# A change to a kernel

A Trainium2 kernel in raw Bass. Each change is traced through the code before it is run; then its result is given, and at the end why.

## The inputs

From the reference program:

~~~python
kernel_name = 'mk_decoder_postln_d1_seqx_r8_4bc967'
~~~

The reference program's inputs, by name, type and shape:

~~~text
x: float32 [32, 64, 512]
ctx_4096: float32 [32, 64, 512]
L0_xattn_Wq: float32 [512, 64]
L0_xattn_Wk: float32 [512, 64]
L0_xattn_Wv: float32 [512, 64]
L0_xattn_Wo: float32 [64, 512]
L0_xattn_bo: float32 [64]
L0_xattn_g: float32 [1, 64, 1]
L0_ffn_w_gate: float32 [1376, 512]
L0_ffn_w_up: float32 [1376, 512]
L0_ffn_w_down: float32 [512, 1376]
~~~

## The kernel

This version passes the check below. Parts that the changes do not touch are left out, as marked.

~~~python
import itertools
import math
from contextlib import ExitStack
import concourse.bass as bass
from concourse import mybir
from concourse.bass import ds
ALU = mybir.AluOpType
ACT = mybir.ActivationFunctionType
F32 = mybir.dt.float32
BF16 = mybir.dt.bfloat16
FP8 = mybir.dt.float8e4
I32 = mybir.dt.int32
X = mybir.AxisListType.X
P = 128
class Chain:
    def __init__(self, eng, sem, wait_alone):
        self.eng, self.sem, self.wait_alone, self.count = eng, sem, wait_alone, 0
        self.before_loop = 0
    def link(self, ins, alone=False):
        self.count = self.count + 1
        ins.then_inc(self.sem, 1)
        if alone:
            self.wait_alone(self.eng, self.sem, self.before_loop + self.count)
        else:
            self.eng.wait_ge(self.sem, self.before_loop + self.count)
    def enter(self, i, per_turn):
        self.before_loop = i * per_turn + self.count
        self.per_turn, self.at_entry, self.count = per_turn, self.count, 0
    def leave(self, turns):
        assert self.count == self.per_turn, (self.count, self.per_turn)
        self.count = self.at_entry + turns * self.per_turn
        self.before_loop = 0
class Semaphores:
    pass
def decoder_kernel(nc, x, ctx_in, Wq, Wk, Wv, Wo, bo, g, w_gate, w_up, w_down, out):
    B, C, L = x.shape
    HID, DIM = Wq.shape
    DH = DIM
    HEADS = HID // DH
    FFN = w_gate.shape[0]
    GRP = 32
    T = B * C // P
    NJ = HID // P
    NT = L // P
    KT = L // P
    FT = (FFN + P - 1) // P
    FR = FFN - (FT - 1) * P
    GX, GH = L // GRP, FFN // GRP
    CH = [(0, 15 * GRP), (15 * GRP, 14 * GRP), (29 * GRP, 14 * GRP)]
    NC = len(CH)
    SCALE = float(DH) ** -0.5
    TINY = 2.0 ** math.floor(math.log2(1e-30))
    LG = L // 4
    CL = 8
    CHUNKS = LG // CL
    with ExitStack() as stack:
        def sb(name, shape, dt=F32):
            return stack.enter_context(nc.sbuf_tensor(name, shape, dt))
        def sem(name):
            return stack.enter_context(nc.semaphore(name))
        bank = [stack.enter_context(nc.psum_tensor(f"bank{i}", [P, 512], F32)) for i in range(8)]
        xt = sb("xt", [P, T, L])
        ident = sb("ident", [P, P])
        ident_bf = sb("ident_bf", [P, P], BF16)
        wg_area = sb("wg_area", [P, KT * FFN // 2])
        wgT = wg_area[:].bitcast(BF16).rearrange("p (k f) -> p k f", k=KT)
        wuT = sb("wuT", [P, KT, FFN], BF16)
        wdT = sb("wdT", [P, FT, L], BF16)
        WqT = sb("WqT", [P, 2, HID])
        WkT = sb("WkT", [P, 2, HID])
        Bs = sb("Bs", [P, NJ, P])
        bo_all = sb("bo_all", [P, C])
        g8 = sb("g8", [P, 1])
        minus_half = sb("minus_half", [P, 4])
        st6 = sb("st6", [P, 6])
        mv = sb("mv", [P, 2])
        carrier = sb("carrier", [1, 16], I32)
        eps_tile = sb("eps_tile", [P, 1])
        vare = sb("vare", [P, 1])
        rstd = sb("rstd", [P, 1])
        AREA = 29264
        big = sb("big", [P, AREA])
        off = 0
        def cut(n):
            nonlocal off
            off += n
            assert off <= AREA
            return big[:, off - n:off]
# ... lines 89 to 104 left out
        wqn = wg_area[:, 0:NJ * 3 * C].rearrange("p (t c) -> p t c", t=NJ)
        wkn = wg_area[:, NJ * 3 * C:NJ * 6 * C].rearrange("p (t c) -> p t c", t=NJ)
        wvn = wg_area[:, NJ * 6 * C:NJ * 7 * C].rearrange("p (t c) -> p t c", t=NJ)
        won = wg_area[0:C, NJ * 7 * C:NJ * 7 * C + HID]
        woT = wg_area[:, NJ * 7 * C + HID:NJ * 8 * C + HID].rearrange("p (t c) -> p t c", t=NJ)
        off = 0
        EK = cut(2 * NJ * L).rearrange("p (b j n) -> p b j n", b=2, j=NJ)
        EQ = cut(2 * NT * HID).rearrange("p (b i h) -> p b i h", b=2, i=NT)
        ET = cut(NT * HID).rearrange("p (i h) -> p i h", i=NT)
        PTs = cut(NJ * L).rearrange("p (j n) -> p j n", j=NJ)
        x1s = cut(L)
        ctxs = big[:, ctx_at:ctx_at + L]
        ctxT = cut(NT * P).rearrange("p (i c) -> p i c", i=NT)
        ATs = cut(HID)
        GTs = cut(NJ * C).rearrange("p (j o) -> p j o", j=NJ)
        Ysb = cut(NT * P).rearrange("p (i o) -> p i o", i=NT)
        Ysq = cut(NT * C).rearrange("p (i o) -> p i o", i=NT)
# ... lines 122 to 145 left out
        shift = cut(1)
        neg_mean = cut(1)
        zero = cut(1)
        s = Semaphores()
        s.consts = sem("consts")
        s.small_loaded = sem("small_loaded")
        s.w_scaled = sem("w_scaled")
        s.w_shifted = sem("w_shifted")
        s.w_clipped = sem("w_clipped")
        s.w_quantized = sem("w_quantized")
        s.w_transposed = sem("w_transposed")
        s.w_copied = sem("w_copied")
        s.proj_transposed = sem("proj_transposed")
        s.proj_copied = sem("proj_copied")
# ... lines 160 to 176 left out
        s.msg_ready = sem("msg_ready")
        s.msg_added = sem("msg_added")
        s.ln_var = sem("ln_var")
        s.ln_shift = sem("ln_shift")
        s.ln_rstd = sem("ln_rstd")
        s.x1_ready = sem("x1_ready")
        s.x1s_ready = sem("x1s_ready")
        s.ctx_loaded = sem("ctx_loaded")
        s.klog_ready = sem("klog_ready")
        s.qlog_ready = sem("qlog_ready")
        s.k_max_ready = sem("k_max_ready")
        s.k_exp_done = sem("k_exp_done")
        s.q_shifted = sem("q_shifted")
        s.q_exp_done = sem("q_exp_done")
        s.q_rec_ready = sem("q_rec_ready")
        s.p_ready = sem("p_ready")
# ... lines 193 to 206 left out
        s.y_normed = sem("y_normed")
# ... lines 208 to 211 left out
        s.x_shifted = sem("x_shifted")
# ... lines 213 to 233 left out
        DN = L // P
        GU = 2 * FT
        ITEMS = DN + GU
        EARLY = 6
        def w_part(h):
            return h // 2 % 2 if isinstance(h, int) and h < EARLY else 1
        def w_cols(h):
            return slice(L * w_part(h), L * w_part(h) + L)
        carriers = itertools.cycle(range(16))
        def wait_alone(dve, semaphore, value):
            dve.wait_ge(semaphore, value)
            if not isinstance(value, int):
                k = next(carriers)
                dve.memset(carrier[:, k:k + 1], 0)
        def x1_index(t):
            return 1 if isinstance(t, int) and t == 0 else 2 * t
        def x2_index(t):
            return 2 * T - 2 if isinstance(t, int) and t == T - 1 else 2 * t + 1
        def groups(a):
            return a.rearrange("p (g k) -> p g k", k=GRP)
        def spread(a, n):
            return a.unsqueeze(2).to_broadcast([a.shape[0], n, GRP])
        block = stack.enter_context(nc.Block())
        @block.sync
        def _(sp):
            sp.dma_start(wqn[:, :, C:2 * C], Wq.rearrange("(t p) c -> p t c", p=P)).then_inc(s.small_loaded, 16)
            sp.dma_start(wkn[:, :, C:2 * C], Wk.rearrange("(t p) c -> p t c", p=P)).then_inc(s.small_loaded, 16)
            sp.dma_start(wvn, Wv.rearrange("(t p) c -> p t c", p=P)).then_inc(s.small_loaded, 16)
            sp.dma_start(won, Wo).then_inc(s.small_loaded, 16)
            sp.dma_start(bo_all[:], bo.rearrange("(a c) -> a c", a=1).to_broadcast([P, C])).then_inc(s.small_loaded, 16)
            for h in range(2):
                sp.dma_start(g8[C * h:C * h + C, :], g.rearrange("a c b -> (a c) b")).then_inc(s.small_loaded, 16)
            def load_down(q):
                sp.dma_start(wst[:, q % 2], w_down[P * q:P * q + P, :]).then_inc(s.w_loaded[q % 2][0], 16)
            def load_gu(h, w, src):
                rows, cols = src.shape
                sp.dma_start(wst[0:rows, w, w_cols(h)], src).then_inc(s.w_loaded[w][w_part(h)], 16)
            for q in range(2):
                load_down(q)
            def load_x64(h):
                sp.dma_start(x64[C * h:C * h + C], x[:, :, L // 2 * h:L // 2 * (h + 1)].rearrange("b c l -> c b l")
                             ).then_inc(s.x_loaded, 16)
            def load_xq(j):
                sp.dma_start(xq[B * j:B * j + B], x[:, :, LG * j:LG * j + LG]).then_inc(s.x_loaded, 16)
            for q in range(2, DN):
                load_x64(q - 2)
                sp.wait_ge(s.w_clipped, q - 1)
                load_down(q)
            for h in range(EARLY + 2):
                if h < 4:
                    load_xq(h)
                    sp.wait_ge(s.w_clipped, DN - 1 + h % 2)
                else:
                    sp.wait_ge(s.w_clipped, DN + h - 3)
                load_gu(h, h % 2, (w_gate, w_up)[h % 2][P * (h // 2):P * (h // 2) + P, :])
            sp.dma_start(xt[:], x_tok).then_inc(s.xt_loaded, 16)
            with sp.Fori(EARLY // 2 + 1, FT - 1) as i:
                for w, src in enumerate((w_gate, w_up)):
                    sp.wait_ge(s.w_clipped, 2 * i + w + DN - 1)
                    load_gu(GU, w, src[ds(i * P, P), :])
            for w, src in enumerate((w_gate, w_up)):
                sp.wait_ge(s.w_clipped, ITEMS - 3 + w)
                load_gu(GU, w, src[(FT - 1) * P:FFN, :])
            sp.dma_start(ctxs, ctx_tok[0]).then_inc(s.ctx_loaded, 16)
            with sp.Fori(1, T) as t:
                sp.wait_ge(s.klog_ready, 8 * t)
                sp.wait_ge(s.ctxT_ready, t)
                sp.dma_start(ctxs, ctx_tok[t]).then_inc(s.ctx_loaded, 16)
            with sp.Fori(0, T) as t:
                sp.wait_ge(s.out_ready, t + 1)
                sp.dma_start(out_tok[t], xo).then_inc(s.out_stored, 16)
            sp.wait_ge(s.out_stored, 16 * T)
        @block.gpsimd
        def _(pool):
            ch = Chain(pool, s.pool_chain, wait_alone)
            ch.link(pool.memset(ident[:], 0.0))
            ch.link(pool.affine_select(out=ident[:], in_=ident[:], compare_op=ALU.not_equal, fill=1.0, base=0,
                                       pattern=[[-1, P]], channel_multiplier=1))
            pool.tensor_copy(ident_bf[:], ident[:]).then_inc(s.consts, 1)
            pool.memset(eps_tile[:], 1e-5).then_inc(s.consts, 1)
            pool.memset(xs_flat, 0.0).then_inc(s.consts, 1)
            pool.memset(pd_flat, 0.0).then_inc(s.consts, 1)
            pool.memset(minus_half[:], -0.5).then_inc(s.consts, 1)
            for w in (wqn, wkn):
                pool.memset(w[:, :, 0:C], 0.0).then_inc(s.consts, 1)
                pool.memset(w[:, :, 2 * C:3 * C], 0.0).then_inc(s.consts, 1)
            pool.wait_ge(s.small_loaded, 16 * 7)
            pool.tensor_scalar(g8[:], g8[:], float(C) ** 0.5, 1.0, ALU.mult, ALU.mult).then_inc(s.g8_ready, 1)
            def shift_w(q, slot, rows, cols):
                pool.wait_ge(s.w_scaled, q + 1)
                gr = (cols.stop - cols.start) // GRP
                src = groups(wst[0:rows, slot, cols])
                pool.tensor_tensor(src, src, spread(q_inv[0:rows, slot, 0:gr], gr),
                                   ALU.mult).then_inc(s.w_shifted, 1)
            def copy_q(c, k, first=False):
                if not first:
                    pool.wait_ge(s.msg_ready, 2 * c - 2)
                pool.tensor_copy(qs[:, k, :, 0].rearrange("p l c -> p c l"), xq[:, :, ds(CL * c, CL)]
                                 ).then_inc(s.qs_ready, 1)
            def norm_scores(c, k):
                pool.wait_ge(s.score_sums_ready, c + 1)
                pool.tensor_tensor(sc[:, k], sc[:, k], s_sum[:, k].unsqueeze(2).to_broadcast([P, CL, B]), ALU.mult
                                   ).then_inc(s.probs_ready, 1)
            for q in range(DN):
                shift_w(q, q % 2, P, slice(0, FFN))
            for h in range(EARLY):
                shift_w(DN + h, h % 2, P, w_cols(h))
            pool.wait_ge(s.x_loaded, 16 * 6)
            for c in range(2):
                copy_q(c, c, True)
# ... lines 344 to 349 left out
            for w in range(2):
                shift_w(ITEMS - 2 + w, w, FR, w_cols(GU))
            def ln_rsqrt(n):
                pool.wait_ge(s.ln_var, n + 1)
                ch.link(pool.tensor_tensor(vare[:], mv[:, 1:2], eps_tile[:], ALU.add))
                pool.tensor_tensor(rstd[:], vare[:], minus_half[:, 0:1], ALU.pow).then_inc(s.ln_rstd, 1)
            def norm_p(b, par):
                pool.wait_ge(s.q_rec_ready, b + 1)
                for i in range(NT):
                    e = EQ[:, par, i].rearrange("p (h d) -> p h d", d=DH)
                    r = qsum[:, par, HEADS * i:HEADS * (i + 1)].unsqueeze(2).to_broadcast([P, HEADS, DH])
                    pool.tensor_tensor(e, e, r, ALU.mult).then_inc(s.p_ready, 1)
            def shift_x(t):
                pool.wait_ge(s.x_scaled, t + 1)
                pool.tensor_tensor(groups(xy), groups(xt[:, t, :]), spread(xk[1], GX), ALU.mult
                                   ).then_inc(s.x_shifted, 1)
            def norm_y(b, par):
                y = Ysb[:, :, C * par:C * par + C]
                pool.wait_ge(s.y_biased, b + 1)
                pool.tensor_tensor(Ysq, y, y, ALU.mult).then_inc(s.y_squared, 1)
                pool.wait_ge(s.y_ss, b + 1)
                ch.link(pool.tensor_tensor(yrn, yss, minus_half[:], ALU.pow))
                pool.tensor_tensor(y, y, yrn.unsqueeze(2).to_broadcast([P, NT, C]), ALU.mult).then_inc(s.y_normed, 1)
            def slot(b, par, t, front=True, y=True):
                ahead = par == 0 and not (isinstance(t, int) and t == T - 1)
                if ahead:
                    ln_rsqrt(x1_index(t))
                if y:
                    norm_y(b - 1, 1 - par)
                if par == 1 and not (isinstance(t, int) and t == 0):
                    shift_x(t - 1)
                if ahead:
                    pool.wait_ge(s.qlog_ready, 8 * t + 8)
                    pool.wait_ge(s.x1_ready, t + 2)
                    pool.tensor_copy(x1s, xt[:, t + 1, :]).then_inc(s.x1s_ready, 1)
                if par == 0 and y:
                    ln_rsqrt(x2_index(t))
                if front:
                    norm_p(b + 1, 1 - par)
            ln_rsqrt(0)
            pool.wait_ge(s.x1_ready, 1)
            pool.tensor_copy(x1s, xt[:, 0, :]).then_inc(s.x1s_ready, 1)
            norm_p(0, 0)
            slot(0, 0, 0, y=False)
            slot(1, 1, 0)
            with pool.Fori(1, T - 1) as t:
                ch.enter(t - 1, 4)
                slot(2 * t, 0, t)
# ... lines 398 to 404 left out
            def ln_shift(t):
                n = 2 * T + t
                pool.wait_ge(s.ln_var, n + 1)
                pool.tensor_tensor(neg_mean, zero, mv[:, 0:1], ALU.subtract)
                ch.link(pool.tensor_tensor(vare[:], mv[:, 1:2], eps_tile[:], ALU.add))
                if not (isinstance(t, int) and t == 0):
                    pool.wait_ge(s.out_ready, t)
                ch.link(pool.tensor_tensor(rstd[:], vare[:], minus_half[:, 0:1], ALU.pow))
                pool.tensor_tensor(shift, neg_mean, rstd[:], ALU.mult).then_inc(s.ln_shift, 1)
            def scale_h(t):
                pool.wait_ge(s.h_inv_ready, t + 1)
                pool.tensor_tensor(groups(hy), groups(hh), spread(hk[1], GH), ALU.mult).then_inc(s.hy_ready, 1)
# ... lines 417 to 428 left out
        def _(dve):
            ch = Chain(dve, s.dve_chain, wait_alone)
            def group_scales(src, amax, inv, scale):
                ch.link(dve.tensor_reduce(amax, groups(src), X, ALU.max, apply_absolute_value=True))
                ch.link(dve.tensor_scalar(amax.bitcast(I32), amax.bitcast(I32), 0x7F800000, None, ALU.bitwise_and))
                ch.link(dve.tensor_scalar(scale, amax, TINY, 2.0 ** -7, ALU.max, ALU.mult))
                return dve.tensor_scalar(inv.bitcast(I32), scale.bitcast(I32), -1.0, float(254 << 23),
                                         ALU.mult, ALU.add)
            def to_fp8(o8, y):
                return dve.tensor_scalar(o8, y, 240.0, -240.0, ALU.min, ALU.max, saturate=False)
            def scale_w(q, slot, rows, cols, loaded):
                gr = (cols.stop - cols.start) // GRP
                dve.wait_ge(s.w_loaded[slot][cols.start // L], loaded)
                group_scales(wst[0:rows, slot, cols],
                             *(a[0:rows, slot, 0:gr] for a in (q_amax, q_inv, q_scale))).then_inc(s.w_scaled, 1)
            def quantize_w(q, slot, rows, cols, first=False):
                n = cols.stop - cols.start
                gr = n // GRP
                wait_alone(dve, s.w_shifted, q + 1)
                to_fp8(w8[0:rows, slot, 0:n], wst[0:rows, slot, cols]).then_inc(s.w_clipped, 1)
                wait_alone(dve, s.w_clipped, q + 1)
                if not first:
                    wait_alone(dve, s.w_transposed, q - 1)
                dve.tensor_tensor(groups(wbf[0:rows, slot, 0:n]), groups(w8[0:rows, slot, 0:n]),
                                  spread(q_scale[0:rows, slot, 0:gr], gr), ALU.mult).then_inc(s.w_quantized, 1)
            def early_loaded(h):
                return (16 * (DN // 2) + 16 * (h // 4 + 1)) if w_part(h) == 0 else 16 * ((h + 2) // 4)
            for q in range(2):
                scale_w(q, q, P, slice(0, FFN), 16)
            for q in range(DN):
                quantize_w(q, q % 2, P, slice(0, FFN), q < 2)
                if q + 2 < DN:
                    scale_w(q + 2, q % 2, P, slice(0, FFN), 32)
                else:
# ... lines 463 to 468 left out
            def shift_scores(c, k):
                dve.wait_ge(s.scores_ready, c + 1)
                scores = bank[k][:, 0:CL * B].rearrange("p (l m) -> p l m", m=B)
                ch.link(dve.tensor_reduce(s_max[:, k], scores, X, ALU.max))
                dve.tensor_tensor(sc[:, k], scores, s_max[:, k].unsqueeze(2).to_broadcast([P, CL, B]),
                                  ALU.subtract).then_inc(s.scores_shifted, 1)
            def probs(c, k):
                dve.wait_ge(s.exp_ready, c + 1)
                ch.link(dve.tensor_reduce(s_sum[:, k], sc[:, k], X, ALU.add))
                dve.reciprocal(s_sum[:, k], s_sum[:, k]).then_inc(s.score_sums_ready, 1)
            def transpose_probs(c, k, first=False):
                dve.wait_ge(s.probs_ready, c + 1)
                if not first:
                    dve.wait_ge(s.pd_ready, c - 1)
                dve.transpose(pT[:, k].rearrange("p l m -> p (l m)"),
                              sc[:, k].rearrange("p l m -> p (l m)")).then_inc(s.pT_ready, 1)
# ... lines 485 to 521 left out
            def ln_stats(src):
                ch.link(dve.bn_stats(st6[:], src), alone=True)
                dve.bn_aggr(mv[:], st6[:]).then_inc(s.ln_var, 1)
            def ln_apply(n, dst, src, stored=0):
                if not isinstance(stored, int) or stored:
                    dve.wait_ge(s.out_stored, stored)
                dve.wait_ge(s.ln_rstd, n + 1)
                return dve.tensor_scalar(dst, src, mv[:, 0:1], rstd[:], ALU.subtract, ALU.mult)
            def layernorm(n, dst, src, stored=0):
                ln_stats(src)
                return ln_apply(n, dst, src, stored)
# ... lines 533 to 544 left out
            def q_sum(b, par, i):
                dve.wait_ge(s.q_exp_done, 4 * b + i + 1)
                ch.link(dve.tensor_reduce(qsum[:, par, HEADS * i:HEADS * (i + 1)],
                                          EQ[:, par, i].rearrange("p (h d) -> p h d", d=DH), X, ALU.add))
            def q_recs(b, par):
                dve.reciprocal(qsum[:, par], qsum[:, par]).then_inc(s.q_rec_ready, 1)
            def bias_y(b, par):
                dve.wait_ge(s.y_ready, b + 1)
                dve.tensor_tensor(Ysb[:, :, C * par:C * par + C],
                                  bank[6][:, 0:NT * C].rearrange("p (i o) -> p i o", o=C),
                                  bo_all[:].unsqueeze(1).to_broadcast([P, NT, C]), ALU.add).then_inc(s.y_biased, 1)
            def sum_y(b):
                dve.wait_ge(s.y_squared, b + 1)
                ch.link(dve.tensor_reduce(yss, Ysq, X, ALU.add))
                dve.tensor_scalar(yss, yss, 1e-24, None, ALU.max).then_inc(s.y_ss, 1)
# ... lines 560 to 569 left out
            def add_y(t):
                dve.wait_ge(s.yT_ready, t + 1)
                dve.scalar_tensor_tensor(out=xt[:, t, :], in0=bank[7][:], scalar=g8[:, 0:1], in1=xt[:, t, :],
                                         op0=ALU.mult, op1=ALU.add).then_inc(s.x2_added, 1)
                wait_alone(dve, s.x2_added, t + 1)
                ln_stats(xt[:, t, :])
            def scale_x(t):
                wait_alone(dve, s.x2_ready, t + 1)
                group_scales(xt[:, t, :], *xk).then_inc(s.x_scaled, 1)
            def quantize_x(t):
                wait_alone(dve, s.x_shifted, t + 1)
                ch.link(to_fp8(x8, xy), alone=True)
                if not (isinstance(t, int) and t == 0):
                    wait_alone(dve, s.xq_ready, t)
                dve.tensor_tensor(groups(xqn), groups(x8), spread(xk[2], GX), ALU.mult).then_inc(s.xqn_ready, 1)
            def slot(b, par, t, front=True, y=True):
                even, ahead = par == 0, par == 0 and not (isinstance(t, int) and t == T - 1)
                f, fp = b + 1, 1 - par
                if front:
                    maxima(f, fp, 0)
                if ahead:
                    ln_stats(xt[:, t + 1, :])
                if front:
                    maxima(f, fp, 1)
                    q_sum(f, fp, 0)
                if ahead:
                    ln_apply(x1_index(t), xt[:, t + 1, :], xt[:, t + 1, :]).then_inc(s.x1_ready, 1)
                if y:
                    bias_y(b - 1, fp)
                if front:
                    q_sum(f, fp, 1)
                if y:
                    sum_y(b - 1)
                quantizes = not even and not (isinstance(t, int) and t == 0)
                if quantizes:
                    scale_x(t - 1)
                if front:
                    maxima(f, fp, 2)
                    q_sum(f, fp, 2)
                if even and y:
                    add_y(t - 1)
                if quantizes:
                    quantize_x(t - 1)
                if front:
                    maxima(f, fp, 3)
                    q_sum(f, fp, 3)
                    q_recs(f, fp)
                if even and y:
                    ln_apply(x2_index(t), xt[:, t - 1, :], xt[:, t - 1, :]).then_inc(s.x2_ready, 1)
                scale_g(b, par)
# ... lines 620 to 651 left out
            def quantize_h(t):
                wait_alone(dve, s.hy_ready, t + 1)
                ch.link(to_fp8(h8, hy), alone=True)
                if not (isinstance(t, int) and t == 0):
                    dve.wait_ge(s.hT_ready, 2 * t)
                wait_alone(dve, s.h_inv_ready, t + 1)
                dve.tensor_tensor(groups(hq), groups(h8), spread(hk[2], GH), ALU.mult).then_inc(s.hq_ready, 1)
            def add_down(t):
                dve.wait_ge(s.down_ready, t + 1)
                if not (isinstance(t, int) and t == 0):
                    wait_alone(dve, s.out_ready, t)
                ch.link(dve.tensor_tensor(yo, xt[:, t, :], bank[7][:], ALU.add), alone=True)
                ln_stats(yo)
# ... lines 665 to 674 left out
            ch.leave(T - 2)
            add_down(T - 1)
        @block.scalar
        def _(act):
            def copy(dst, src):
                return act.activation(dst, src, ACT.Copy)
            for w, dst in enumerate((WqT, WkT)):
                for par in range(2):
                    act.wait_ge(s.proj_transposed, 2 * w + par + 1)
                    copy(dst[:, par], bank[4 + 2 * w + par][:]).then_inc(s.proj_copied, 1)
            act.wait_ge(s.wo_transposed, 1)
            copy(woT, bank[4][:, 0:NJ * C].rearrange("p (t c) -> p t c", t=NJ)).then_inc(s.wo_copied, 1)
            act.wait_ge(s.b_ready, 1)
            for h in range(2):
                act.activation(Bs[:, :, C * h:C * h + C], bank[5 + h][:, 0:NJ * C].rearrange("p (j o) -> p j o", j=NJ),
                               ACT.Copy, scale=SCALE).then_inc(s.b_copied, 1)
            def copy_gu(q, w, rows, r0):
                act.wait_ge(s.w_transposed, q + 1)
                src = bank[2 + w][:].bitcast(BF16)[:, 0:KT * P].rearrange("p (k r) -> p k r", k=KT)
                copy((wgT, wuT)[w][:, :, r0], src[:, :, 0:rows]).then_inc(s.w_copied, 1)
            def copy_down(q, w):
                act.wait_ge(s.w_transposed, q + 1)
                lo = bank[2 * w][:].bitcast(BF16).rearrange("p (f o) -> p f o", o=P)
                hi = bank[2 * w + 1][:].bitcast(BF16).rearrange("p (f o) -> p f o", o=P)
                o0 = slice(P * q, P * q + P)
                copy(wdT[:, 0:8, o0], lo)
                copy(wdT[:, 8:FT - 1, o0], hi[:, 0:FT - 9])
                copy(wdT[0:FR, FT - 1, o0], hi[0:FR, FT - 9]).then_inc(s.w_copied, 1)
            for q in range(DN):
                copy_down(q, q % 2)
            for h in range(EARLY - 1):
                copy_gu(DN + h, h % 2, P, slice(h // 2 * P, h // 2 * P + P))
            act.wait_ge(s.consts, 9)
            act.wait_ge(s.x_loaded, 16 * 6)
            def copy_x(c, k):
                for h in range(2):
                    rows = slice(C * h, C * h + C)
                    src = x64[rows].rearrange("c n (j l) -> c n j l", j=2)[:, :, :, ds(c * CL, CL)]
                    last = copy(xs[rows, k, :, 2 * h:2 * h + 2].rearrange("c l j n -> c n j l"), src)
                last.then_inc(s.xs_ready, 1)
            def copy_q(c, k, first=False):
                if not first:
                    act.wait_ge(s.msg_ready, 2 * c - 2)
                copy(qs[:, k, :, 1].rearrange("p l c -> p c l"), xq[:, :, ds(CL * c, CL)]).then_inc(s.qs_copied, 1)
            def turn(i, copies=True):
                for k in range(2):
                    c = 2 * i + k
                    act.wait_ge(s.scores_shifted, c + 1)
                    act.activation(sc[:, k], sc[:, k], ACT.Exp, scale=float(C) ** -0.5).then_inc(s.exp_ready, 1)
                    if copies:
                        act.wait_ge(s.scores_ready, c + 1)
# ... lines 726 to 744 left out
            def exps(b, par, i):
                act.wait_ge(s.k_max_ready, 4 * b + i + 1)
                if i == 0 and not (isinstance(b, int) and b < 2):
                    act.wait_ge(s.kT_ready, 4 * b - 4)
                    act.wait_ge(s.gt_copied, 2 * b - 2)
                act.activation(EK[:, par, i], bank[i % 2][:], ACT.Exp, bias=kneg[:, par, i:i + 1],
                               accum_out=ksum[:, par, i:i + 1]).then_inc(s.k_exp_done, 1)
                act.wait_ge(s.q_shifted, 4 * b + i + 1)
                act.activation(EQ[:, par, i], EQ[:, par, i], ACT.Exp).then_inc(s.q_exp_done, 1)
            def copy_k(b, i):
                act.wait_ge(s.kT_ready, 4 * b + i + 1)
                if i == 0 and not (isinstance(b, int) and b == 0):
                    act.wait_ge(s.at_ready, b)
                copy(ET[:, i], bank[2 + i % 2][:]).then_inc(s.kT_copied, 1)
            def copy_p(b, j):
                act.wait_ge(s.pqT_ready, 4 * b + j + 1)
                if j == 0 and not (isinstance(b, int) and b == 0):
                    act.wait_ge(s.y_ready, b)
                copy(PTs[:, j], bank[2 + j % 2][:]).then_inc(s.pqT_copied, 1)
            def slot(b, par, t, front=True):
                late = not (isinstance(b, int) and b == 0)
                f, fp = b + 1, 1 - par
                rows = slice(C * par, C * par + C)
                for i in range(2):
                    copy_k(b, i)
                if front:
                    exps(f, fp, 0)
                if par == 0:
                    act.wait_ge(s.ctxT_ready, t + 1)
                    if late:
                        act.wait_ge(s.at_ready, 2 * t)
                    copy(ctxT, bank[7][:].rearrange("p (i c) -> p i c", i=NT)).then_inc(s.ctxT_copied, 1)
                if front:
                    exps(f, fp, 1)
                for i in range(2, 4):
                    copy_k(b, i)
                if front:
                    exps(f, fp, 2)
                for j in range(2):
                    copy_p(b, j)
                act.wait_ge(s.at_ready, b + 1)
                if late:
                    act.wait_ge(s.gt_ready, b)
                copy(ATs[rows], bank[6][rows, :]).then_inc(s.at_copied, 1)
                if front:
                    exps(f, fp, 3)
                for j in range(2, 4):
                    copy_p(b, j)
            def keep_xq(t):
                act.wait_ge(s.xqn_ready, t + 1)
                copy(xqb[:, t], xqn).then_inc(s.xq_ready, 1)
            for i in range(NT):
                exps(0, 0, i)
            slot(0, 0, 0)
            slot(1, 1, 0)
            with act.Fori(1, T - 1) as t:
                slot(2 * t, 0, t)
                slot(2 * t + 1, 1, t)
# ... lines 803 to 807 left out
            def copy_xT(t, k):
                act.wait_ge(s.xqT_ready, t + 1)
                copy(xqT[:, k], bank[0][:].bitcast(BF16)[:, 0:L].rearrange("p (k n) -> p k n", k=KT)
                     ).then_inc(s.xqT_copied, 1)
            def silu(t):
                for c, (c0, w) in enumerate(CH):
                    act.wait_ge(s.gu_ready, NC * t + c + 1)
                    if not (isinstance(t, int) and t == 0):
                        act.wait_ge(s.h_ready, NC * t + c + 1 - NC)
                    act.activation(hs[:, c0:c0 + w], bank[1 + c][:, 0:w], ACT.Silu).then_inc(s.silu_ready, 1)
# ... lines 818 to 826 left out
            def result(t):
                act.wait_ge(s.ln_shift, t + 1)
                if not (isinstance(t, int) and t == 0):
                    act.wait_ge(s.out_stored, 16 * t)
                act.activation(xo, yo, ACT.Identity, bias=shift, scale=rstd[:]).then_inc(s.out_ready, 1)
            def turn(t, first=False, k=0):
                silu(t)
                if not first:
                    copy_h(t - 1)
                if not (isinstance(t, int) and t == T - 1):
                    copy_xT(t + 1, 1 - k)
                if not first:
                    result(t - 1)
# ... lines 840 to 845 left out
            for k in range(2):
                turn(T - 2 + k, k=k)
            copy_h(T - 1)
            result(T - 1)
        @block.tensor
        def _(pe):
            pe.wait_ge(s.consts, 9)
            pe.wait_ge(s.small_loaded, 16 * 7)
            for w, src in enumerate((wqn, wkn)):
                for par in range(2):
                    for j in range(NJ):
                        last = pe.transpose(bank[4 + 2 * w + par][:, P * j:P * j + P],
                                            src[:, j, C - C * par:3 * C - C * par], ident[:])
                    last.then_inc(s.proj_transposed, 1)
            pe.wait_ge(s.proj_copied, 4)
            for j in range(NJ):
                last = pe.transpose(bank[4][:, C * j:C * j + C], won[:, P * j:P * j + P], ident[0:C, 0:C])
            last.then_inc(s.wo_transposed, 1)
            pe.wait_ge(s.wo_copied, 1)
            for h in range(2):
                rows = slice(C * h, C * h + C)
# ... lines 867 to 871 left out
            def transpose_gu(q, w, rows):
                pe.wait_ge(s.w_quantized, q + 1)
                pe.wait_ge(s.w_copied, q - 1)
                o = bank[2 + w][:].bitcast(BF16)
                for k in range(KT):
                    last = pe.transpose(o[:, P * k:P * k + rows], wbf[0:rows, w, P * k:P * k + P],
                                        ident_bf[0:rows, 0:rows])
                last.then_inc(s.w_transposed, 1)
# ... lines 880 to 935 left out
            def logits(b, par, t, i):
                late = i >= 2 or not (isinstance(b, int) and b == 0)
                if i == 0 and par == 0:
                    pe.wait_ge(s.ctx_loaded, 16 * t + 16)
                if late:
                    pe.wait_ge(s.k_exp_done, 4 * b + i - 1)
                pe.matmul(bank[i % 2][:], WkT[:, par, P * i:P * i + P], ctxs, start=True, stop=True
                          ).then_inc(s.klog_ready, 1)
                if i == 0 and par == 0:
                    pe.wait_ge(s.x1s_ready, t + 1)
                if late:
                    pe.wait_ge(s.q_shifted, 4 * b + i - 1)
                pe.matmul(bank[4 + i % 2][:], x1s[:, P * i:P * i + P], WqT[:, par], start=True, stop=True
                          ).then_inc(s.qlog_ready, 1)
            def transpose_k(b, par, i):
                if i == 0:
                    pe.wait_ge(s.k_exp_done, 4 * b + 4)
                if i >= 2:
                    pe.wait_ge(s.kT_copied, 4 * b + i - 1)
                elif not (isinstance(b, int) and b == 0):
                    pe.wait_ge(s.pqT_copied, 4 * b + i - 1)
                for j in range(NJ):
                    last = pe.transpose(bank[2 + i % 2][:, P * j:P * j + P], EK[:, par, j, P * i:P * i + P], ident[:])
                last.then_inc(s.kT_ready, 1)
# ... lines 960 to 969 left out
            def a_product(b, t, i):
                pe.wait_ge(s.kT_copied, 4 * b + i + 1)
                return pe.matmul(bank[6][:], ctxT[:, i], ET[:, i], start=(i == 0), stop=(i == NT - 1))
            def y_product(b):
                pe.wait_ge(s.gt_copied, 2 * b + 2)
                pe.wait_ge(s.pqT_copied, 4 * b + 4)
                for i in range(NT):
                    for j in range(NJ):
                        last = pe.matmul(bank[6][:, C * i:C * i + C], PTs[:, j, P * i:P * i + P], GTs[:, j],
                                         start=(j == 0), stop=(j == NJ - 1))
                last.then_inc(s.y_ready, 1)
            def transpose_y(t):
                pe.wait_ge(s.y_normed, 2 * t + 2)
                for i in range(NT):
                    last = pe.transpose(bank[7][:, P * i:P * i + P], Ysb[:, i], ident[:])
                last.then_inc(s.yT_ready, 1)
            def slot(b, par, t, front=True, y=True):
                f, fp = b + 1, 1 - par
                ft = t if par == 0 else t + 1
                rows = slice(C * par, C * par + C)
                if front:
                    logits(f, fp, ft, 0)
                for i in range(2):
                    transpose_k(b, par, i)
                if par == 0:
                    if y:
                        pe.wait_ge(s.gt_copied, 2 * b)
                    for i in range(NT):
                        last = pe.transpose(bank[7][:, P * i:P * i + P], ctxs[:, P * i:P * i + P], ident[:])
                    last.then_inc(s.ctxT_ready, 1)
                if front:
                    logits(f, fp, ft, 1)
                if y:
                    y_product(b - 1)
                for i in range(2, 4):
                    transpose_k(b, par, i)
                if par == 0:
                    pe.wait_ge(s.ctxT_copied, t + 1)
                if front:
                    logits(f, fp, ft, 2)
                if y:
                    pe.wait_ge(s.y_biased, b)
                for i in range(4):
                    last = a_product(b, t, i)
                last.then_inc(s.at_ready, 1)
                for j in range(2):
                    transpose_p(b, par, j)
                if par == 0 and y:
                    transpose_y(t - 1)
                if front:
                    logits(f, fp, ft, 3)
                for j in range(2, 4):
                    transpose_p(b, par, j)
                pe.wait_ge(s.at_copied, b + 1)
                if par == 0 and y:
                    pe.wait_ge(s.x2_added, t)
                if par == 1:
                    pe.wait_ge(s.gt_copied, 2 * b)
                for j in range(NJ):
                    last = pe.matmul(bank[7][:, P * j:P * j + P], ATs[rows, P * j:P * j + P], Bs[rows, j],
                                     start=True, stop=True)
                last.then_inc(s.gt_ready, 1)
# ... lines 1032 to 1042 left out
            def transpose_x(t):
                pe.wait_ge(s.xq_ready, t + 1)
                if not (isinstance(t, int) and t == 0):
                    pe.wait_ge(s.xqT_copied, t)
                o = bank[0][:].bitcast(BF16)
                for k in range(KT):
                    last = pe.transpose(o[:, P * k:P * k + P], xqb[:, t, P * k:P * k + P], ident_bf[:])
                last.then_inc(s.xqT_ready, 1)
# ... lines 1051 to 1081 left out
            def turn(t, k, first=False):
                gate_up(t, k)
                if not first:
                    transpose_h(t - 1)
                if not (isinstance(t, int) and t == T - 1):
                    transpose_x(t + 1)
                if not first:
                    down(t - 1)
# ... lines 1090 to 1100 left out
_INS = ["x", "ctx_4096", "L0_xattn_Wq", "L0_xattn_Wk", "L0_xattn_Wv", "L0_xattn_Wo", "L0_xattn_bo", "L0_xattn_g",
        "L0_ffn_w_gate", "L0_ffn_w_up", "L0_ffn_w_down"]
def kernel(**inputs):
# ... lines 1104 to 1108 left out
    for name in _INS:
        a = np.ascontiguousarray(inputs[name])
        arrays[f"in_{name}_dram"] = a
        args.append(nc.dram_tensor(f"in_{name}_dram", a.shape, mybir.dt.from_np(a.dtype), kind="ExternalInput").ap())
    out = nc.dram_tensor("out_0_dram", inputs["x"].shape, F32, kind="ExternalOutput").ap()
# ... lines 1114 to 1117 left out
~~~

## The check

Each version is built for the chip and then run in the instruction-level simulator with its race detector on. The run must end, and the outputs must be finite and agree with the reference within bounds. A version can fail by a data race, a semaphore race, a deadlock, NaN or inf, wrong values, a read of memory that it has not written, or a refusal by the build. The simulator fills memory that was never written with NaN and refuses most reads of bytes that still belong to an earlier tile. The race detector takes semaphore waits and drains, with what follows from them, as order. Queue order serves between TensorE's matmuls and transposes, except in the row-tile case below; on another engine it does not order a compute instruction's write after an earlier compute instruction's read, whatever the distance. It also counts as data races, when nothing orders them, two engines on one PSUM bank and 32-partition quadrant, reads included; two matmuls from different row tiles of one tiling mode into one bank and quadrant; and two Pool instructions in which different Q7 cores both read or both write the same 16 partitions, the cores being counted from each operand's start partition. A wait on an engine's compute instruction covers its earlier compute instructions. Most reads of SBUF or PSUM bytes last written under another tensor's name are refused, padding included.

## Change 1, to the kernel above

~~~diff
--- before.py
+++ after.py
@@ -8,9 +8,11 @@
 ACT = mybir.ActivationFunctionType
 F32 = mybir.dt.float32
 BF16 = mybir.dt.bfloat16
+FP16 = mybir.dt.float16
 FP8 = mybir.dt.float8e4
 I32 = mybir.dt.int32
 X = mybir.AxisListType.X
+XY = mybir.AxisListType.XY
 P = 128
 class Chain:
     def __init__(self, eng, sem, wait_alone):
@@ -66,11 +68,15 @@
         wgT = wg_area[:].bitcast(BF16).rearrange("p (k f) -> p k f", k=KT)
         wuT = sb("wuT", [P, KT, FFN], BF16)
         wdT = sb("wdT", [P, FT, L], BF16)
-        WqT = sb("WqT", [P, 2, HID])
+        Wqs = sb("Wqs", [P, HID])
+        Wq2 = sb("Wq2", [P, 2, HID], FP16)
+        q_scales = sb("q_scales", [P, 2])
         WkT = sb("WkT", [P, 2, HID])
         Bs = sb("Bs", [P, NJ, P])
         bo_all = sb("bo_all", [P, C])
         g8 = sb("g8", [P, 1])
+        ones = sb("ones", [1, P])
+        wq_max = sb("wq_max", [P, 2])
         minus_half = sb("minus_half", [P, 4])
         st6 = sb("st6", [P, 6])
         mv = sb("mv", [P, 2])
@@ -112,7 +118,8 @@
         EQ = cut(2 * NT * HID).rearrange("p (b i h) -> p b i h", b=2, i=NT)
         ET = cut(NT * HID).rearrange("p (i h) -> p i h", i=NT)
         PTs = cut(NJ * L).rearrange("p (j n) -> p j n", j=NJ)
-        x1s = cut(L)
+        x1d = cut(2 * L).rearrange("p (b l) -> p b l", b=2)
+        x1p = cut(L).bitcast(FP16).rearrange("p (b l) -> p b l", b=2)
         ctxs = big[:, ctx_at:ctx_at + L]
         ctxT = cut(NT * P).rearrange("p (i c) -> p i c", i=NT)
         ATs = cut(HID)
@@ -149,6 +156,14 @@
         s = Semaphores()
         s.consts = sem("consts")
         s.small_loaded = sem("small_loaded")
+        s.q_max_ready = sem("q_max_ready")
+        s.q_max_transposed = sem("q_max_transposed")
+        s.q_scales_ready = sem("q_scales_ready")
+        s.q_scales_spread = sem("q_scales_spread")
+        s.q_scales_copied = sem("q_scales_copied")
+        s.q_scaled = sem("q_scaled")
+        s.q_high_ready = sem("q_high_ready")
+        s.q_low_ready = sem("q_low_ready")
         s.w_scaled = sem("w_scaled")
         s.w_shifted = sem("w_shifted")
         s.w_clipped = sem("w_clipped")
@@ -180,7 +195,9 @@
         s.ln_shift = sem("ln_shift")
         s.ln_rstd = sem("ln_rstd")
         s.x1_ready = sem("x1_ready")
-        s.x1s_ready = sem("x1s_ready")
+        s.x1d_loaded = sem("x1d_loaded")
+        s.x1_high_ready = sem("x1_high_ready")
+        s.x1_split = sem("x1_split")
         s.ctx_loaded = sem("ctx_loaded")
         s.klog_ready = sem("klog_ready")
         s.qlog_ready = sem("qlog_ready")
@@ -256,7 +273,8 @@
         block = stack.enter_context(nc.Block())
         @block.sync
         def _(sp):
-            sp.dma_start(wqn[:, :, C:2 * C], Wq.rearrange("(t p) c -> p t c", p=P)).then_inc(s.small_loaded, 16)
+            for h in range(2):
+                sp.dma_start(wqn[:, :, C * h:C * h + C], Wq.rearrange("(t p) c -> p t c", p=P)).then_inc(s.small_loaded, 16)
             sp.dma_start(wkn[:, :, C:2 * C], Wk.rearrange("(t p) c -> p t c", p=P)).then_inc(s.small_loaded, 16)
             sp.dma_start(wvn, Wv.rearrange("(t p) c -> p t c", p=P)).then_inc(s.small_loaded, 16)
             sp.dma_start(won, Wo).then_inc(s.small_loaded, 16)
@@ -294,8 +312,17 @@
             for w, src in enumerate((w_gate, w_up)):
                 sp.wait_ge(s.w_clipped, ITEMS - 3 + w)
                 load_gu(GU, w, src[(FT - 1) * P:FFN, :])
+            def load_x1d(t):
+                sp.wait_ge(s.x1_ready, t + 1)
+                if not (isinstance(t, int) and t == 0):
+                    sp.wait_ge(s.x1_split, 2 * t)
+                for b in range(2):
+                    for h in range(2):
+                        sp.dma_start(x1d[C * h:C * h + C, b], xt[C * b:C * b + C, t, :]).then_inc(s.x1d_loaded, 16)
             sp.dma_start(ctxs, ctx_tok[0]).then_inc(s.ctx_loaded, 16)
+            load_x1d(0)
             with sp.Fori(1, T) as t:
+                load_x1d(t)
                 sp.wait_ge(s.klog_ready, 8 * t)
                 sp.wait_ge(s.ctxT_ready, t)
                 sp.dma_start(ctxs, ctx_tok[t]).then_inc(s.ctx_loaded, 16)
@@ -314,10 +341,10 @@
             pool.memset(xs_flat, 0.0).then_inc(s.consts, 1)
             pool.memset(pd_flat, 0.0).then_inc(s.consts, 1)
             pool.memset(minus_half[:], -0.5).then_inc(s.consts, 1)
-            for w in (wqn, wkn):
-                pool.memset(w[:, :, 0:C], 0.0).then_inc(s.consts, 1)
-                pool.memset(w[:, :, 2 * C:3 * C], 0.0).then_inc(s.consts, 1)
-            pool.wait_ge(s.small_loaded, 16 * 7)
+            pool.memset(wkn[:, :, 0:C], 0.0).then_inc(s.consts, 1)
+            pool.memset(wkn[:, :, 2 * C:3 * C], 0.0).then_inc(s.consts, 1)
+            pool.memset(ones[:], 1.0).then_inc(s.consts, 1)
+            pool.wait_ge(s.small_loaded, 16 * 8)
             pool.tensor_scalar(g8[:], g8[:], float(C) ** 0.5, 1.0, ALU.mult, ALU.mult).then_inc(s.g8_ready, 1)
             def shift_w(q, slot, rows, cols):
                 pool.wait_ge(s.w_scaled, q + 1)
@@ -334,6 +361,8 @@
                 pool.wait_ge(s.score_sums_ready, c + 1)
                 pool.tensor_tensor(sc[:, k], sc[:, k], s_sum[:, k].unsqueeze(2).to_broadcast([P, CL, B]), ALU.mult
                                    ).then_inc(s.probs_ready, 1)
+            pool.wait_ge(s.q_high_ready, 1)
+            pool.tensor_tensor(Wq2[:, 1], Wqs[:], Wq2[:, 0], ALU.subtract).then_inc(s.q_low_ready, 1)
             for q in range(DN):
                 shift_w(q, q % 2, P, slice(0, FFN))
             for h in range(EARLY):
@@ -353,6 +382,9 @@
                 pool.wait_ge(s.ln_var, n + 1)
                 ch.link(pool.tensor_tensor(vare[:], mv[:, 1:2], eps_tile[:], ALU.add))
                 pool.tensor_tensor(rstd[:], vare[:], minus_half[:, 0:1], ALU.pow).then_inc(s.ln_rstd, 1)
+            def split_x1(b, par):
+                pool.wait_ge(s.x1_high_ready, b + 1)
+                pool.tensor_tensor(x1p[C:P, par], x1d[C:P, par], x1p[C:P, par], ALU.subtract).then_inc(s.x1_split, 1)
             def norm_p(b, par):
                 pool.wait_ge(s.q_rec_ready, b + 1)
                 for i in range(NT):
@@ -378,17 +410,15 @@
                     norm_y(b - 1, 1 - par)
                 if par == 1 and not (isinstance(t, int) and t == 0):
                     shift_x(t - 1)
-                if ahead:
-                    pool.wait_ge(s.qlog_ready, 8 * t + 8)
-                    pool.wait_ge(s.x1_ready, t + 2)
-                    pool.tensor_copy(x1s, xt[:, t + 1, :]).then_inc(s.x1s_ready, 1)
+                if not (isinstance(t, int) and t == T - 1):
+                    split_x1(b + 2, par)
                 if par == 0 and y:
                     ln_rsqrt(x2_index(t))
                 if front:
                     norm_p(b + 1, 1 - par)
             ln_rsqrt(0)
-            pool.wait_ge(s.x1_ready, 1)
-            pool.tensor_copy(x1s, xt[:, 0, :]).then_inc(s.x1s_ready, 1)
+            for b in range(2):
+                split_x1(b, b)
             norm_p(0, 0)
             slot(0, 0, 0, y=False)
             slot(1, 1, 0)
@@ -453,6 +483,18 @@
                                   spread(q_scale[0:rows, slot, 0:gr], gr), ALU.mult).then_inc(s.w_quantized, 1)
             def early_loaded(h):
                 return (16 * (DN // 2) + 16 * (h // 4 + 1)) if w_part(h) == 0 else 16 * ((h + 2) // 4)
+            dve.wait_ge(s.small_loaded, 16 * 8)
+            dve.tensor_reduce(wq_max[:, 0:1], wqn[:, :, 0:C], XY, ALU.max,
+                              apply_absolute_value=True).then_inc(s.q_max_ready, 1)
+            dve.wait_ge(s.q_max_transposed, 1)
+            top, pair = wq_max[0:1, 1:2], q_scales[0:1, :]
+            ch.link(dve.tensor_reduce(top, bank[7][0:1, 0:P], X, ALU.max))
+            ch.link(dve.tensor_scalar(top.bitcast(I32), top.bitcast(I32), 0x7F800000, None, ALU.bitwise_and))
+            ch.link(dve.tensor_scalar(pair[:, 1:2], top, TINY, 2.0 ** -14, ALU.max, ALU.mult))
+            dve.tensor_scalar(pair[:, 0:1].bitcast(I32), pair[:, 1:2].bitcast(I32), -1.0, float(254 << 23),
+                              ALU.mult, ALU.add).then_inc(s.q_scales_ready, 1)
+            dve.wait_ge(s.q_scales_spread, 1)
+            dve.tensor_copy(q_scales[:], bank[7][:, P:P + 2]).then_inc(s.q_scales_copied, 1)
             for q in range(2):
                 scale_w(q, q, P, slice(0, FFN), 16)
             for q in range(DN):
@@ -678,10 +720,14 @@
         def _(act):
             def copy(dst, src):
                 return act.activation(dst, src, ACT.Copy)
-            for w, dst in enumerate((WqT, WkT)):
-                for par in range(2):
-                    act.wait_ge(s.proj_transposed, 2 * w + par + 1)
-                    copy(dst[:, par], bank[4 + 2 * w + par][:]).then_inc(s.proj_copied, 1)
+            act.wait_ge(s.proj_transposed, 1)
+            act.wait_ge(s.q_scales_copied, 1)
+            act.activation(Wqs[:], bank[4][:], ACT.Identity, scale=q_scales[:, 0:1]).then_inc(s.q_scaled, 1)
+            act.wait_ge(s.q_scaled, 1)
+            copy(Wq2[:, 0], Wqs[:]).then_inc(s.q_high_ready, 1)
+            for par in range(2):
+                act.wait_ge(s.proj_transposed, par + 2)
+                copy(WkT[:, par], bank[5 + par][:]).then_inc(s.proj_copied, 1)
             act.wait_ge(s.wo_transposed, 1)
             copy(woT, bank[4][:, 0:NJ * C].rearrange("p (t c) -> p t c", t=NJ)).then_inc(s.wo_copied, 1)
             act.wait_ge(s.b_ready, 1)
@@ -704,7 +750,7 @@
                 copy_down(q, q % 2)
             for h in range(EARLY - 1):
                 copy_gu(DN + h, h % 2, P, slice(h // 2 * P, h // 2 * P + P))
-            act.wait_ge(s.consts, 9)
+            act.wait_ge(s.consts, 8)
             act.wait_ge(s.x_loaded, 16 * 6)
             def copy_x(c, k):
                 for h in range(2):
@@ -750,7 +796,13 @@
                 act.activation(EK[:, par, i], bank[i % 2][:], ACT.Exp, bias=kneg[:, par, i:i + 1],
                                accum_out=ksum[:, par, i:i + 1]).then_inc(s.k_exp_done, 1)
                 act.wait_ge(s.q_shifted, 4 * b + i + 1)
-                act.activation(EQ[:, par, i], EQ[:, par, i], ACT.Exp).then_inc(s.q_exp_done, 1)
+                act.activation(EQ[:, par, i], EQ[:, par, i], ACT.Exp, scale=q_scales[:, 1:2]
+                               ).then_inc(s.q_exp_done, 1)
+            def high_x1(b, par):
+                act.wait_ge(s.x1d_loaded, 64 * (b // 2 + 1) if isinstance(b, int) else 32 * (b - par) + 64)
+                if not (isinstance(b, int) and b < 2):
+                    act.wait_ge(s.qlog_ready, 4 * b - 4)
+                copy(x1p[:, par], x1d[:, par]).then_inc(s.x1_high_ready, 1)
             def copy_k(b, i):
                 act.wait_ge(s.kT_ready, 4 * b + i + 1)
                 if i == 0 and not (isinstance(b, int) and b == 0):
@@ -786,6 +838,8 @@
                 if late:
                     act.wait_ge(s.gt_ready, b)
                 copy(ATs[rows], bank[6][rows, :]).then_inc(s.at_copied, 1)
+                if not (isinstance(t, int) and t == T - 1):
+                    high_x1(b + 2, par)
                 if front:
                     exps(f, fp, 3)
                 for j in range(2, 4):
@@ -793,6 +847,8 @@
             def keep_xq(t):
                 act.wait_ge(s.xqn_ready, t + 1)
                 copy(xqb[:, t], xqn).then_inc(s.xq_ready, 1)
+            for b in range(2):
+                high_x1(b, b)
             for i in range(NT):
                 exps(0, 0, i)
             slot(0, 0, 0)
@@ -849,15 +905,23 @@
             result(T - 1)
         @block.tensor
         def _(pe):
-            pe.wait_ge(s.consts, 9)
-            pe.wait_ge(s.small_loaded, 16 * 7)
-            for w, src in enumerate((wqn, wkn)):
-                for par in range(2):
-                    for j in range(NJ):
-                        last = pe.transpose(bank[4 + 2 * w + par][:, P * j:P * j + P],
-                                            src[:, j, C - C * par:3 * C - C * par], ident[:])
-                    last.then_inc(s.proj_transposed, 1)
-            pe.wait_ge(s.proj_copied, 4)
+            pe.wait_ge(s.consts, 8)
+            pe.wait_ge(s.small_loaded, 16 * 8)
+            for j in range(NJ):
+                last = pe.transpose(bank[4][:, P * j:P * j + P], wqn[:, j, 0:2 * C], ident[:])
+            last.then_inc(s.proj_transposed, 1)
+            for par in range(2):
+                for j in range(NJ):
+                    last = pe.transpose(bank[5 + par][:, P * j:P * j + P], wkn[:, j, C - C * par:3 * C - C * par],
+                                        ident[:])
+                last.then_inc(s.proj_transposed, 1)
+            pe.wait_ge(s.q_max_ready, 1)
+            pe.transpose(bank[7][0:1, 0:P], wq_max[:, 0:1], ident[:]).then_inc(s.q_max_transposed, 1)
+            pe.wait_ge(s.q_scales_ready, 1)
+            pe.matmul(bank[7][:, P:P + 2], ones[:], q_scales[0:1, :], start=True, stop=True
+                      ).then_inc(s.q_scales_spread, 1)
+            pe.wait_ge(s.q_scaled, 1)
+            pe.wait_ge(s.proj_copied, 2)
             for j in range(NJ):
                 last = pe.transpose(bank[4][:, C * j:C * j + C], won[:, P * j:P * j + P], ident[0:C, 0:C])
             last.then_inc(s.wo_transposed, 1)
@@ -941,12 +1005,14 @@
                     pe.wait_ge(s.k_exp_done, 4 * b + i - 1)
                 pe.matmul(bank[i % 2][:], WkT[:, par, P * i:P * i + P], ctxs, start=True, stop=True
                           ).then_inc(s.klog_ready, 1)
-                if i == 0 and par == 0:
-                    pe.wait_ge(s.x1s_ready, t + 1)
+                if i == 0:
+                    pe.wait_ge(s.x1_split, b + 1)
                 if late:
                     pe.wait_ge(s.q_shifted, 4 * b + i - 1)
-                pe.matmul(bank[4 + i % 2][:], x1s[:, P * i:P * i + P], WqT[:, par], start=True, stop=True
-                          ).then_inc(s.qlog_ready, 1)
+                for part in range(2):
+                    last = pe.matmul(bank[4 + i % 2][:], x1p[:, par, P * i:P * i + P], Wq2[:, part],
+                                     start=(part == 0), stop=(part == 1))
+                last.then_inc(s.qlog_ready, 1)
             def transpose_k(b, par, i):
                 if i == 0:
                     pe.wait_ge(s.k_exp_done, 4 * b + 4)
~~~

### Trace

1. Hunks in order.
- Names `FP16`, `XY`.
- `WqT` goes; new `Wqs` [P,HID] f32, `Wq2` [P,2,HID] fp16, `q_scales`, `ones` [1,P], `wq_max`.
- `x1s` (L words) becomes `x1d` (2L words) and `x1p` (L words viewed as fp16), all in `big`.
- Eight new `q_*` semaphores; `x1s_ready` becomes `x1d_loaded`, `x1_high_ready`, `x1_split`.
- SP: Wq loaded twice into `wqn[:, :, 0:2C]`; `load_x1d(t)` issues four SBUF-to-SBUF DMAs.
- Pool: `wqn` memsets go, `ones` memset comes; low part `Wq2[:, 1]`; `split_x1` replaces the `x1s` copy.
- DVE: scale chain through `wq_max`, `bank[7]`, `q_scales`.
- ACT: `Wqs`, `Wq2[:, 0]`, `WkT` from banks 5 and 6; scale on the q Exp; `high_x1`.
- PE: transposes into banks 4, 5, 6; bank 7 scale steps; two fp16 matmuls per q logit tile.

2. Shapes. `g8[C*h:C*h+C]` for h in 0..1 fills 128 partitions, so C = 64. `4 * b + i` gives NT = 4, L = 512. `bank[4][:]` copied to `Wqs` gives HID = 512. `CH` sums to 43·32, so FFN = 1376, FT = 11.

3. Counts. `small_loaded`: 2+1+1+1+1+2 = 8 DMAs, matching `16 * 8`. `consts`: ident_bf, eps, xs, pd, minus_half, two `wkn`, `ones` = 8, matching both waits for 8. `proj_transposed` reaches 3; ACT waits 1, 2, 3. `proj_copied` reaches 2, as PE waits.

4. Space. Second phase of `big`: EK 4096, EQ 4096, ET 2048, PTs 2048, x1d 1024, x1p 512, ctxT 512, ATs 512, GTs 256, Ysb 512, Ysq 256 = 15872 words of 29264. The cuts after `Ysq` are left out, so `assert off <= AREA` cannot be totalled. Outside `big`, `Wqs` + `Wq2` take 2048 + 2048 bytes, as `WqT` did; the rest is about 0.5 KiB.

5. Does the shift of offsets hit `ctxs`? `ctxs = big[:, ctx_at:ctx_at + L]` is a fixed window, and `ctx_at` is set in left-out lines. Every second-phase cut from `ctxT` on moves by 1024 words. Whether a live buffer now covers the window is not shown. It stays an open risk.

6. Scale chain on bank 7. DVE reduces `wqn[:, :, 0:C]` after `small_loaded` 128. PE transposes after `q_max_ready`. DVE reads after `q_max_transposed`. PE's matmul into columns 128:130 waits `q_scales_ready`, which covers DVE's earlier bank read. DVE's copy over `q_scales[:]` waits `q_scales_spread`, so PE's read of `q_scales[0:1]` and DVE's writes of `pair` are finished. ACT reads after `q_scales_copied`. Later PE work follows `q_scaled`, which follows that copy, so bank 7 is free again. The transpose (128 rows) and the K = 1 matmul are separated by semaphore waits.

7. Bank 4, 5, 6 reuse. The `won` transposes into bank 4 follow `pe.wait_ge(s.q_scaled, 1)`. Banks 5 and 6 are released by `proj_copied` 2. `wqn[:, :, 2C:3C]` is no longer set, and the reads stay within `0:2 * C`. The first `copy_gu` write over `wg_area` comes on ACT after `q_scales_copied`, which covers DVE's read of `wqn`.

8. `Wq2`. ACT waits `q_scaled` before copying `Wqs`; Pool waits `q_high_ready`, then writes `Wq2[:, 1]` and increments `q_low_ready`. No printed line waits on `q_low_ready`. PE first reads `Wq2[:, 1]` after `x1_split` ≥ 1, a later Pool instruction, and such a wait covers earlier ones. Start-up cycle? Pool's wait needs ACT ← DVE ← PE ← `consts` and `small_loaded`, all incremented earlier.

9. The `x1` pipeline, counts.
- `load_x1d(0)`: waits `x1_ready` 1; `x1d_loaded` → 64. `high_x1(0)`, `(1)` wait 64·1.
- `load_x1d(1)`: waits `x1_ready` 2, `x1_split` 2; → 128. `high_x1(2)`, `(3)` wait 64·2.
- In the loop, b+2 = 2t+2+par gives 32(2t+2)+64 = 64(t+2), the end of load t+1. For t = 1: 192.
- Load t+1 waits `x1_split` 2t+2, which follows all `high_x1` waits of load t, so no later increment can meet an earlier wait.
- Last: slots with t = T−1 skip; `high_x1` and `split_x1` run for b = 0..2T−1, loads for t = 0..T−1.
- `high_x1(b)` overwrites `x1p[:, par]` after `qlog_ready` 4b−4, the end of logits(b−2). `qlog_ready` still counts one per tile. PE waits `x1_split` b+1.

10. Who orders the DMA read of `xt[:, t]` before `add_y(t)` writes it? `add_y(t)` waits `yT_ready` t+1, from PE slot 2t+2, after logits(2t+1) waited `x1_split` 2t+2 ← `high_x1` ← `x1d_loaded`. Ordered.

11. Deadlock in slot b = 2t? ACT `high_x1(2t+2)` needs load t+1. That needs `x1_ready` t+2 (DVE `ln_apply`, early in slot 2t, needing `maxima(f,·,1)` and `exps(f,0)`, both ahead of `high_x1`) and `x1_split` 2t+2 (Pool slot 2t−1). SP's preceding ctx load t waits `klog_ready` 8t and `ctxT_ready` t, from slots 2t−2. The ctx load t+1 now trails load t+1 and is needed by logits(2t+2) in slot 2t+1. Pool's `split_x1(2t+2)` blocks `ln_rsqrt(x2_index)` and `norm_p(2t+1)`. ACT reaches `high_x1` after `at_ready` b+1 and `copy_p(b, 0..1)`, which need `norm_p(b)` and `y_biased`, both earlier. `qlog_ready` 4b+4 came from the previous slot. `maxima`, `transpose_p`, `scale_g` are partly left out; the printed waits show no cycle.

12. Old contents under `x1d`, `x1p`. The first writes follow `x1_ready` 1, the gate the `x1s` copy had, but the region is three times larger and its first-phase occupants are left out. SP issues the load after its last `load_gu`; overlap with a staging buffer cannot be read off. `x1p` is written on all 128 partitions by `high_x1` before Pool or PE reads it.

13. Pool operand legality. In `split_x1` all three operands start at partition 64, so each core reads and writes the same 16 partitions in the race detector's counting. Operands are SBUF only. The fp16 views start on 4-byte boundaries. Matmul operands are both fp16, N = 512, fp32 out.

14. Values. `xt` tile t holds batch 2t+b on partitions 64b..64b+63; `x1d[:, b]` holds it on both halves. After the split, rows 0:64 hold the high part, rows 64:128 the low part. `bank[4]` holds Wqᵀ on both halves. The two matmuls sum (xh+xl)·(Wh+Wl). Scale: top = 2^e, `pair[1]` = 2^(e−14), and 254<<23 minus its bits gives 2^(14−e), exact in fp32. Scaled weights stay under 2^15, inside fp16. Logits are scaled by 2^(14−e); the max shift is linear, and `scale=q_scales[:, 1:2]` undoes it in the Exp. `maxima` is left out.

15. Weighing. No printed line gives a race, a bad count, a cycle or wrong arithmetic. What remains is unseen layout (steps 4, 5, 12) and builder acceptance of the K = 1 matmul. The riskiest new access is the DMA overwrite of `x1d`, closed by `sp.wait_ge(s.x1_split, 2 * t)`. The forecast is a pass.

Verdict before the run: it passes the check (chance of passing: 66 in 100).

### Result

The version failed with a data race.

~~~text
RaceCondition: Serialization hazard (Pool instruction with Q7 core 0 reading SBUF partitions 64-79 then Pool instruction with Q7 core 4 reading SBUF partitions 64-79): the earlier instruction is Pool instruction #79 and engine Pool is only synchronized with Pool instructions through #78 when the current instruction issues; two Q7 cores both reading, or both writing, the same 16 SBUF partitions at the same time can corrupt data and hang the Pool engine (seen on trn2 hardware). Make the Pool engine wait for the earlier instruction's completion before it issues the current one.
Earlier instruction:
I-287 :  PL TensorTensor wait:S[x1_high_ready]>=2 out=[dt.float16@big_set+3772928:[[58528, 64], [1, 512]]] in=[dt.float32@big_set+1885696:[[29264, 64], [1, 512]], dt.float16@big_set+3772928:[[58528, 64], [1, 512]]] op=AluOpType.subtract  update:S[x1_split]++1
Current instruction:
I-289 :  PL TensorTensor wait:S[q_rec_ready]>=1 out=[dt.float32@big_set+4096:[[29264, 128], [1, 512]]] in=[dt.float32@big_set+4096:[[29264, 128], [1, 512]], dt.float32@big_set+15936:[[29264, 128], [1, 8], [0, 64]]] op=AluOpType.mult  update:S[p_ready]++1
~~~

## Why change 1 failed

Another version passed the same check. Against the failing version (the hunks that bear on the fault; 3 others are left out):

~~~diff
--- before.py
+++ after.py
@@ -382,9 +382,15 @@
                 pool.wait_ge(s.ln_var, n + 1)
                 ch.link(pool.tensor_tensor(vare[:], mv[:, 1:2], eps_tile[:], ALU.add))
                 pool.tensor_tensor(rstd[:], vare[:], minus_half[:, 0:1], ALU.pow).then_inc(s.ln_rstd, 1)
+            def keep_x1(t):
+                pool.wait_ge(s.x1_ready, t + 1)
+                if not (isinstance(t, int) and t == 0):
+                    pool.wait_ge(s.x1d_loaded, 64 * t)
+                pool.tensor_copy(x1n, xt[:, t, :]).then_inc(s.x1n_ready, 1)
             def split_x1(b, par):
                 pool.wait_ge(s.x1_high_ready, b + 1)
                 pool.tensor_tensor(x1p[C:P, par], x1d[C:P, par], x1p[C:P, par], ALU.subtract).then_inc(s.x1_split, 1)
+                pool.wait_ge(s.x1_split, b + 1)
             def norm_p(b, par):
                 pool.wait_ge(s.q_rec_ready, b + 1)
                 for i in range(NT):
@@ -410,6 +416,13 @@
                     norm_y(b - 1, 1 - par)
                 if par == 1 and not (isinstance(t, int) and t == 0):
                     shift_x(t - 1)
+                if ahead:
+                    keep_x1(t + 1)
+                    pool.wait_ge(s.x1n_ready, t + 2)
+                elif isinstance(t, int) and t == 0:
+                    pool.wait_ge(s.y_normed, b)
+                elif par == 1:
+                    pool.wait_ge(s.x_shifted, t)
                 if not (isinstance(t, int) and t == T - 1):
                     split_x1(b + 2, par)
                 if par == 0 and y:
@@ -417,6 +430,8 @@
                 if front:
                     norm_p(b + 1, 1 - par)
             ln_rsqrt(0)
+            keep_x1(0)
+            pool.wait_ge(s.x1n_ready, 1)
             for b in range(2):
                 split_x1(b, b)
             norm_p(0, 0)
~~~

The cause is the new `split_x1`, whose operands `x1p[C:P, par]` and `x1d[C:P, par]` start at partition 64. The check counts Q7 cores from each operand's start partition, so core 0 serves partitions 64-79 there. In a full-height instruction, core 4 serves them.

The prologue runs `split_x1(1, 1)` (I-287, waiting `x1_high_ready`>=2) and then `norm_p(0, 0)` (I-289, 128 partitions). I-289 waits only on `q_rec_ready`>=1, and by the message nothing orders it after I-287. Two different cores can therefore read partitions 64-79 at once, although the buffers are disjoint. The rule comes from the check's text and the message. In the passing kernel, `norm_p(0, 0)` followed a full-height copy into `x1s`, so the cores matched.

The repair adds `pool.wait_ge(s.x1_split, b + 1)` after the split, which removes the reported pair. The Pool waits on `x1n_ready`, `y_normed` and `x_shifted` cover the instruction ahead of the split. That pair is likely the same hazard, but it was not run separately. These are real completion waits, not silencing.

The Trainium skill, GPSIMD Engine Reference, says consecutive Pool instructions do not hold the cores back from one another. The message reports harm seen on trn2.

The trace in hindsight. Step 13 stopped short: "all three operands start at partition 64, so each core reads and writes the same 16 partitions in the race detector's counting". It compared operands within one instruction, while the check's rule concerns two Pool instructions. Counting from the start partition gives core 0 for partitions 64-79 in `split_x1` and core 4 in any `[P, ...]` neighbour.

No step compared the split's cores with those of its Pool neighbours; step 11 names `norm_p(2t+1)` behind the split, but only as blocked by it. The prologue prints `split_x1(b, b)` directly before `norm_p(0, 0)`, whose only wait is `pool.wait_ge(s.q_rec_ready, b + 1)`. That count needs the q logits of b = 0, which wait `x1_split` 1, while the second split raises it to 2.

Step 15's "No printed line gives a race" is therefore false. Step 11's sources hold: `klog_ready` 8t and `ctxT_ready` t both come from slot 2t−2. The counts in steps 3 and 9 recount correctly.

To carry over. When a change adds a Pool instruction whose operands start at a partition other than 0, compare it with the Pool instructions before and after it, counting cores from each operand's start partition. Where different Q7 cores would both read or both write the same 16 partitions, require a wait that covers the earlier Pool instruction, or an explicit drain, on both sides, even when the buffers are disjoint.
